# A change to a kernel

A Trainium2 kernel in Tile for eight cores. Each change is traced through the code before it is run; then its result is given, and at the end why.

## The inputs

From the reference program:

~~~python
kernel_name = 'mk_seq_preln_d1_jaxref_r4_b929b8'
~~~

The reference program's inputs, by name, type and shape, before any split over the cores:

~~~text
L0_attn_x: bfloat16 [4, 2048, 256]
L0_attn_W_in: bfloat16 [1024, 256]
L0_attn_conv_w: bfloat16 [512, 1, 4]
L0_attn_conv_b: bfloat16 [512]
L0_attn_W_x: bfloat16 [33, 512]
L0_attn_W_dt: bfloat16 [512, 1]
L0_attn_b_dt: bfloat16 [512]
L0_attn_A_log: bfloat16 [16]
L0_attn_D: bfloat16 [512]
L0_attn_W_out: bfloat16 [256, 512]
L0_ffn_w1_w: bfloat16 [1024, 256]
L0_ffn_w1_s: bfloat16 [1024]
L0_ffn_w2_w: bfloat16 [1024, 256]
L0_ffn_w2_s: bfloat16 [1024]
L0_ffn_h1_w: bfloat16 [1024, 1024]
L0_ffn_h1_s: bfloat16 [1024]
L0_ffn_h2_w: bfloat16 [1024, 1024]
L0_ffn_h2_s: bfloat16 [1024]
L0_ffn_w3_w: bfloat16 [256, 1024]
L0_ffn_w3_s: bfloat16 [256]
~~~

## The kernel

This version passes the check below. Parts that the changes do not touch are left out, as marked.

~~~python
import concourse.bass as bass
import concourse.tile as tile
from concourse import mybir
from concourse.masks import make_identity
BF = mybir.dt.bfloat16
F32 = mybir.dt.float32
ALU = mybir.AluOpType
ACTF = mybir.ActivationFunctionType
ENG = mybir.EngineType
CORES = [list(range(8))]
CHUNKS = (256, 512, 512, 512, 256)
TM = max(CHUNKS)
STARTS = tuple(sum(CHUNKS[:i]) for i in range(len(CHUNKS)))
# ... lines 14 to 31 left out
def kernel(tc, ins, outs):
    nc = tc.nc
    out = outs[0]
    x = ins["L0_attn_x"]
    pid = nc.partition_id()
    half = pid % 2
    batch = pid // 2
    with (
# ... lines 40 to 46 stand in the diff
        ident = cp.tile([128, 128], BF, name="ident")
        mhalf = cp.tile([128, 4], F32, name="mhalf")
        wn = cp.tile([128, 6, 256], BF, name="wn")
        wx = cp.tile([33, 4, 128], BF, name="wx")
        cw = cp.tile([128, 4, 4], BF, name="cw")
        cb = cp.tile([128, 4], BF, name="cb")
        wdt = cp.tile([33, 256], BF, name="wdt")
        bdt = cp.tile([128, 2], BF, name="bdt")
# ... lines 55 to 65 left out
        state = cp.tile([128, 32, 2], F32, name="state")
        warm = cp.tile([128, 1], F32, name="warm")
# ... lines 68 to 71 left out
        def load_x(c):
            T, t0 = CHUNKS[c], STARTS[c]
            xt = wp.tile([128, TM // 128, 256], BF, name="xt", tag="xt")
            nc.sync.dma_start(
                out=xt[:, : T // 128, :],
                in_=x[bass.ds(batch, 1), t0 : t0 + T, :].rearrange("o (j p) d -> p (o j) d", p=128),
            )
            xts[c] = xt
        WSPEC = (
            ("w1", 128, 256, "yall"),
            ("w2", 128, 256, "yc"),
            ("W_out", 32, 512, "yy"),
            ("h1", 128, 1024, "hh0"),
            ("h2", 128, 1024, "g1"),
            ("w3", 32, 1024, "wnat"),
        )
        wnat = {}
# ... lines 89 to 94 stand in the diff
                nc.sync.dma_start(
                    out=wn[:, 2 * i : 2 * i + 2, :],
                    in_=w_in[bass.ds(off, 256), :].rearrange("(k p) c -> p k c", p=128),
                )
            for nm, rows, cols, tag in WSPEC:
                t = wp.tile([128, 1024], BF, name="wnat", tag=tag, bufs=1)
                src = ins["L0_attn_W_out" if nm == "W_out" else f"L0_ffn_{nm}_w"]
                nc.sync.dma_start(out=t[:rows, :cols], in_=src[:, :])
                wnat[nm] = t
            nc.sync.dma_start(out=bdt[:], in_=ins["L0_attn_b_dt"][:].rearrange("(k p) -> p k", p=128))
            load_x(1)
            for i, off in enumerate((own, oth)):
                nc.gpsimd.dma_start(
                    out=cw[:, 2 * i : 2 * i + 2, :],
                    in_=ins["L0_attn_conv_w"][bass.ds(off, 256), :, :].rearrange("(k p) o t -> p k (o t)", p=128),
                )
                nc.scalar.dma_start(
# ... lines 112 to 132 stand in the diff
        def setup_weights():
            for g in range(2):
                for k in range(2):
                    pt = pm.tile([128, 3, 128], BF, name="pt", tag="m")
                    for j in range(3):
                        nc.tensor.transpose(pt[:, j, :], wn[:, 3 * g + j, 128 * k : 128 * k + 128], ident[:])
                    nc.scalar.copy(winT[:, k, 3 * g : 3 * g + 3, :], pt[:])
        def setup_wx():
            pt = pm.tile([128, 4, 64], BF, name="pt", tag="m")
            for j in range(4):
                nc.tensor.transpose(pt[:, j, :33], wx[:, j, :], ident[:33, :33])
            nc.scalar.copy(wxT[:], pt[:, :, :33])
        def setup_conv():
            nc.vector.tensor_copy(cwf[:], cw[:])
            for e in range(4):
                for k in range(4):
                    nc.vector.tensor_scalar_mul(cdiag[:, e, k, :], ident[:], cwf[:, e, k : k + 1])
            nc.vector.tensor_copy(cbf[:], cb[:])
            nc.vector.tensor_copy(bdtf[:], bdt[:])
        def setup_d():
            nc.vector.tensor_copy(dskf[:], dsk[:])
            for e in range(2):
                nc.vector.tensor_scalar_mul(ddiag[:, e, :], ident[:], dskf[:, e : e + 1])
        def setup_a():
            nc.scalar.activation(aneg[:], alog[:], ACTF.Exp)
            nc.scalar.mul(aneg[:], aneg[:], -1.0)
        NW1, NH, NW3, NWO = 256, 1024, 256, 128
        o_w1, o_w2, o_wo = 0, NW1, 2 * NW1
# ... lines 161 to 163 left out
        NTOT = o_w3 + NW3
        wall = cp.tile([128, 8, NTOT], BF, name="wall")
        def weights():
            wmine = wp.tile([128, NTOT], BF, name="wmine", tag="oall", bufs=1)
            nc.vector.tensor_copy(scf[:], sc5[:])
            offs = {"w1": o_w1, "w2": o_w2, "W_out": o_wo, "h1": o_h1, "h2": o_h2, "w3": o_w3}
            scol = {"w1": 0, "w2": 1, "h1": 2, "h2": 3, "w3": 4}
            for nm, rows, cols, _ in WSPEC:
                t = wnat[nm]
                if nm in scol:
                    j = scol[nm]
                    nc.vector.tensor_scalar_mul(t[:rows, :cols], t[:rows, :cols], scf[:rows, j : j + 1])
                else:
                    nc.vector.tensor_scalar_mul(t[:rows, :cols], t[:rows, :cols], 0.5)
                nb = cols // 128
                pt = pm.tile([128, nb, rows], BF, name="pt", tag="m")
                for j in range(nb):
                    nc.tensor.transpose(pt[:, j, :], t[:rows, 128 * j : 128 * j + 128], ident[:rows, :rows])
                off = offs[nm]
                nc.vector.tensor_copy(wmine[:, off : off + nb * rows].rearrange("p (j r) -> p j r", r=rows), pt[:])
                yield
            with tc.collective(replica_groups=CORES, shared_outs=[wall[:]], sems=1) as cc:
                (recv,) = cc.sems
                cc.remote_dma_broadcast_einops(wall[:], wmine[:], remote_sem=recv, repeat="R p f -> S p R f")
                cc.wait_inc(recv, 16, acquire=[wall[:]])
        def ln_stats(src):
            n = len(src)
            st = wp.tile([128, 4, 6], F32, name="lnst", tag="lnst")
            mv = wp.tile([128, 4, 2], F32, name="lnmv", tag="lnmv")
            rs = wp.tile([128, 4, 1], F32, name="lnrs", tag="lnrs")
# ... lines 194 to 200 left out
        def ln_pow(st, src):
            rs, p, n = st[1], src[0].shape[0], len(src)
            nc.gpsimd.tensor_tensor(rs[:p, :n, :], rs[:p, :n, :], mhalf[:p, :n].unsqueeze(2), ALU.pow)
        def ln_norm(src, dst, st):
            mv, rs = st
            p = src[0].shape[0]
            for j in range(len(src)):
                nc.vector.tensor_scalar(dst[j], src[j], mv[:p, j, 0:1], rs[:p, j, :], ALU.subtract, ALU.mult)
        class A:
            def __init__(self, c):
                self.c, self.T = c, CHUNKS[c]
            def stats(self):
                n = self.T // 128
                xt = xts.pop(self.c)
                self.src = [xt[:, j, :] for j in range(n)]
                self.st = ln_stats(self.src)
            def pow(self):
                ln_pow(self.st, self.src)
            def norm(self):
                T, n = self.T, self.T // 128
                xn = wp.tile([128, TM // 128, 256], BF, name="xn", tag="xn", bufs=1)
                ln_norm(self.src, [xn[:, j, :] for j in range(n)], self.st)
                self.xnT = wp.tile([128, 2, TM], BF, name="xnT", tag="xnT")
                pt = pm.tile([128, 2, TM], BF, name="pt", tag="m")
                for j in range(n):
                    for k in range(2):
                        nc.tensor.transpose(
                            pt[:, k, 128 * j : 128 * j + 128], xn[:, j, 128 * k : 128 * k + 128], ident[:]
                        )
                nc.scalar.copy(self.xnT[:, :, :T], pt[:, :, :T])
            def inproj(self):
                T = self.T
                self.xpad = xpad = wp.tile([128, 4, TM + 4], BF, name="xpad", tag="xpad", bufs=1)
                if self.c == 0:
                    nc.vector.memset(xpad[:, :, 0:4], 0.0)
                else:
                    nc.scalar.copy(xpad[:, :, 0:4], halo[:])
                for e in range(4):
                    pp = pm.tile([128, TM], F32, name="pp", tag="m")
# ... lines 240 to 243 left out
                    nc.scalar.copy(xpad[:, e, 4 : T + 4], pp[:, :T])
                nc.scalar.copy(halo[:], xpad[:, :, T : T + 4])
            def conv(self):
                T = self.T
                self.xc = wp.tile([128, 4, TM], BF, name="xc", tag="xc")
                for e in range(4):
                    pp = pm.tile([128, TM], F32, name="pp", tag="m")
                    for k in range(4):
                        nc.tensor.matmul(
                            pp[:, :T],
                            lhsT=cdiag[:, e, k, :],
                            rhs=self.xpad[:, e, k + 1 : k + 1 + T],
                            start=k == 0,
                            stop=k == 3,
                        )
                    nc.scalar.activation(self.xc[:, e, :T], pp[:, :T], ACTF.Silu, bias=cbf[:, e : e + 1])
            def ssm_(self):
                T = self.T
                ps = pm.tile([33, TM], F32, name="ps", tag="m")
                for e in range(4):
                    nc.tensor.matmul(
                        ps[:, :T], lhsT=wxT[:, e, :], rhs=self.xc[:, e, :T], start=e == 0, stop=e == 3
                    )
                self.ssm = ssm = wp.tile([33, TM], BF, name="ssm", tag="ssm")
                nc.scalar.copy(ssm[:, :T], ps[:, :T])
                self.bcd = dp.tile([32, T], BF, name="bcd", tag="bcd")
                nc.sync.dma_start(out=self.bcd[:, :], in_=ssm[0:32, :T])
                self.bb, self.cc = [], []
                self.bcast(0)
            def dt_(self):
                T, ssm = self.T, self.ssm
                self.dt = wp.tile([128, 2, TM + 2], BF, name="dt", tag="dt")
                nc.vector.memset(self.dt[:, :, 0:2], 1e30)
                for e in range(2):
                    pp = pm.tile([128, TM], F32, name="pp", tag="m")
                    nc.tensor.matmul(
                        pp[:, :T], lhsT=wdt[:, 128 * e : 128 * e + 128], rhs=ssm[:, :T], start=True, stop=True
                    )
                    nc.scalar.activation(self.dt[:, e, 2 : T + 2], pp[:, :T], ACTF.Softplus, bias=bdtf[:, e : e + 1])
            def bcast(self, q):
                T = self.T
                for lst, nm, r in ((self.bb, "bb", 4 * q), (self.cc, "cc_", 16 + 4 * q)):
                    dst = wp.tile([128, 4, TM], BF, name=nm, tag=nm, bufs=6 if nm == "bb" else 5)
                    nc.sync.dma_start(
                        out=dst[:, :, :T],
                        in_=self.bcd[r : r + 4, :].unsqueeze(0).to_broadcast([128, 4, T]),
                    )
                    lst.append(dst)
            def dtx_(self):
                T = self.T
                self.dtx = wp.tile([128, 2, TM], BF, name="dtx", tag="dtx")
                nc.vector.tensor_tensor(
                    self.dtx[:, :, :T], self.dt[:, :, 2 : T + 2], self.xc[:, 0:2, :T], ALU.mult
                )
        class S:
            def __init__(self, a):
                self.a, self.c, self.T = a, a.c, a.T
                self.av, self.hv = {}, {}
            def exps(self, i):
                T = self.T
                t = sp.tile([128, 4 * (TM + 2)], BF, name="a", tag="a", bufs=5)
                for d in range(2):
                    nc.scalar.activation(
                        t[:, 2 * d * (T + 2) : 2 * (d + 1) * (T + 2)].rearrange("p (e t) -> p e t", e=2),
                        self.a.dt[:, :, : T + 2],
                        ACTF.Exp,
                        scale=aneg[:, 2 * i + d : 2 * i + d + 1],
                    )
                self.av[i] = t
            def rows(self, i):
                return self.hv[i][:, : 4 * (self.T + 2)].rearrange("p (d e t) -> p d e t", d=2, e=2)
            def head(self, i):
                self.hv[i] = sp.tile([128, 4 * (TM + 2)], BF, name="h", tag="h", bufs=4)
                nc.gpsimd.tensor_copy(
                    self.rows(i)[:, :, :, 0:2].rearrange("p d e t -> p (d e) t"),
                    state[:, 4 * i : 4 * i + 4, :],
                )
            def yinit(self):
                T, a = self.T, self.a
                self.yp = yp = py.tile([128, 2, TM], F32, name="yp", tag="yp")
                for e in range(2):
                    for k in range(2):
                        nc.tensor.matmul(
# ... lines 327 to 366 stand in the diff
                    for d in range(2):
                        nc.tensor.matmul(
                            self.yp[:, e, :T], lhsT=ident[:], rhs=v[:, d, e, 2 : T + 2], start=False, stop=(i == 7 and d == 1)
                        )
                self.hv.pop(i)
            def gate_act(self):
                T = self.T
                self.th = wp.tile([128, 2, TM], F32, name="th", tag="th", bufs=1)
                nc.scalar.activation(self.th[:, :, :T], self.yp[:, :, :T], ACTF.Tanh, scale=0.5)
            def gate_mul(self):
                T, ts = self.T, self.T // 8
                self.yy = wp.tile([128, 8, 2, ts], BF, name="yy", tag="yy", bufs=1)
                for e in range(2):
                    nc.vector.scalar_tensor_tensor(
                        self.yy[:, :, e, :],
                        self.th[:, e, :T].rearrange("p (s i) -> p s i", s=8),
                        1.0,
                        self.yp[:, e, :T].rearrange("p (s i) -> p s i", s=8),
                        ALU.add,
# ... lines 386 to 393 stand in the diff
                ts, pid_ = self.ts, pid
                self.yall = wp.tile([128, 8, 2, ts], BF, name="yall", tag="yall", bufs=1)
                with tc.collective(replica_groups=CORES, shared_outs=[self.yall[:]], sems=1) as cc:
                    (recv,) = cc.sems
                    inc = cc.remote_dma_broadcast_einops(
                        self.yall[:].rearrange("p r k i -> p (r k i)"),
                        self.yy[:].rearrange("p s k i -> p (s k i)"),
                        remote_sem=recv,
                        rearrange="R p (S f) -> S p (R f)",
                    )
                    cc.wait_inc(recv, inc, acquire=[self.yall[:]])
                t0 = STARTS[self.c]
                self.xr = wp.tile([128, TM // 256, 256], BF, name="xr", tag="xr")
                for b in range(4):
                    p0, m = (b * ts) % 128, (b * ts) // 128
                    nc.sync.dma_start(out=self.xr[p0 : p0 + ts, m, :], in_=x[b, bass.ds(t0 + pid * ts, ts), :])
            def outproj(self):
                nt, rows = self.nt, self.rows
                yv = self.yall[:].rearrange("p (b h) k i -> p b h k i", h=2)
                yc = wp.tile([128, 4, 256], BF, name="yc", tag="yc", bufs=1)
                for r in range(4):
# ... lines 415 to 421 stand in the diff
                            px[:rows, m, :],
                            lhsT=yc[:, r, 128 * m : 128 * m + rows],
                            rhs=wall[:, :, o_wo + 32 * r : o_wo + 32 * r + 32],
                            start=r == 0 and m == 0,
                            stop=False,
                            skip_group_check=True,
                        )
                    nc.tensor.matmul(
                        px[:rows, m, :],
                        lhsT=ident[:rows, :rows],
                        rhs=self.xr[:rows, m, :],
# ... lines 433 to 436 left out
            def stats(self):
                self.src = [self.px[: self.rows, m, :] for m in range(self.nm)]
                self.st = ln_stats(self.src)
            def pow(self):
                ln_pow(self.st, self.src)
            def norm(self):
                nt, rows = self.nt, self.rows
                xn = wp.tile([128, TM // 256, 256], BF, name="xn2", tag="xn2", bufs=1)
                ln_norm(self.src, [xn[:rows, m, :] for m in range(self.nm)], self.st)
                self.zT = wp.tile([128, 2, 256], BF, name="zT", tag="zT", bufs=1)
                pt = pm.tile([128, 2, 256], BF, name="ptf", tag="m")
                for m in range(self.nm):
                    for k in range(2):
                        nc.tensor.transpose(
                            pt[:, k, 128 * m : 128 * m + rows],
                            xn[:rows, m, 128 * k : 128 * k + 128],
# ... lines 453 to 501 stand in the diff
                    for k in range(8):
                        nc.tensor.matmul(
                            self.px[:rows, m, :],
                            lhsT=self.src_[:, k, 128 * m : 128 * m + rows],
                            rhs=wall[:, :, o_w3 + 32 * k : o_w3 + 32 * k + 32],
                            start=False,
                            stop=k == 7,
                            skip_group_check=True,
                        )
                self.osend = wp.tile([128, nm, 256], BF, name="osend", tag="osend", bufs=1)
                nc.scalar.copy(self.osend[:rows], self.px[:rows, :nm, :])
            def finish(self):
                nm, ts, T = self.nm, self.ts, self.T
                oall = wp.tile([128, 8, nm, 256], BF, name="oall", tag="oall", bufs=1)
                with tc.collective(replica_groups=CORES, shared_outs=[oall[:]], sems=1) as cc:
                    (recv,) = cc.sems
                    inc = cc.remote_dma_broadcast_einops(
# ... lines 519 to 521 left out
                        repeat="R p f -> S p R f",
                    )
                    cc.wait_inc(recv, inc, acquire=[oall[:]])
                t0 = STARTS[self.c]
                for b in range(4):
                    p0, m = (b * ts) % 128, (b * ts) // 128
                    nc.sync.dma_start(
# ... lines 529 to 542 stand in the diff
            a = A(0)
            a.stats()
            a.pow()
            late_loads()
            setup_weights()
            a.norm()
            setup_conv()
            setup_wx()
# ... lines 551 to 728 stand in the diff
~~~

## The check

Each version is built for the chip and then run in the instruction-level simulator with its race detector on. The run must end, and the outputs must be finite and agree with the reference within bounds. A version can fail by a data race, a semaphore race, a deadlock, NaN or inf, wrong values, a read of memory that it has not written, or a refusal by the build. The simulator fills memory that was never written with NaN and refuses most reads of bytes that still belong to an earlier tile. Tile gives a tile its slot at its first write; tiles of one tag take their slots in the order in which the code first writes them, while other ready work may be reordered; a deadlock over slots is found when the kernel is built.

## Change 1, to the kernel above

~~~diff
--- before.py
+++ after.py
@@ -40,7 +40,7 @@
         tc.sbuf_pool(name="const", bufs=1) as cp,
         tc.sbuf_pool(name="work", bufs=2) as wp,
         tc.sbuf_pool(name="scan", bufs=2) as sp,
-        tc.psum_pool(name="pmisc", bufs=5) as pm,
+        tc.psum_pool(name="pmisc", bufs=4) as pm,
         tc.psum_pool(name="py", bufs=1) as py,
         tc.tile_pool(name="dram", bufs=2, space=bass.MemoryType.DRAM) as dp,
     ):
@@ -89,6 +89,12 @@
         sc5 = cp.tile([128, 5], BF, name="sc5")
         scf = cp.tile([128, 5], F32, name="scf")
         def setup_loads():
+            nc.vector.memset(sc5[:], 0.0)
+            nc.vector.memset(wdt[:], 0.0)
+            nc.vector.memset(mhalf[:], -0.5)
+            nc.vector.memset(state[:], 0.0)
+            nc.vector.memset(warm[:], 0.0)
+            make_identity(nc, ident[:])
             load_x(0)
             w_in = ins["L0_attn_W_in"]
             for i, off in enumerate((own, oth, 512 + half * 256)):
@@ -112,21 +118,15 @@
                     out=wx[:, 2 * i : 2 * i + 2, :],
                     in_=ins["L0_attn_W_x"][:, bass.ds(off, 256)].rearrange("r (k p) -> r k p", p=128),
                 )
-            for j, (nm, rows) in enumerate((("w1", 128), ("w2", 128), ("h1", 128), ("h2", 128), ("w3", 32))):
-                nc.scalar.dma_start(out=sc5[:rows, j : j + 1], in_=ins[f"L0_ffn_{nm}_s"][:].unsqueeze(1))
-            nc.vector.memset(mhalf[:], -0.5)
-            nc.vector.memset(state[:], 0.0)
-            nc.vector.memset(warm[:], 0.0)
-            nc.vector.memset(sc5[:], 0.0)
-            nc.vector.memset(wdt[:], 0.0)
             nc.scalar.activation(warm[:], warm[:], ACTF.Silu)
-            make_identity(nc, ident[:])
         def late_loads():
             for i, off in enumerate((own, oth)):
                 nc.gpsimd.dma_start(
                     out=cb[:, 2 * i : 2 * i + 2],
                     in_=ins["L0_attn_conv_b"][bass.ds(off, 256)].rearrange("(k p) -> p k", p=128),
                 )
+            for j, (nm, rows) in enumerate((("w1", 128), ("w2", 128), ("h1", 128), ("h2", 128), ("w3", 32))):
+                nc.gpsimd.dma_start(out=sc5[:rows, j : j + 1], in_=ins[f"L0_ffn_{nm}_s"][:].unsqueeze(1))
             nc.gpsimd.dma_start(out=wdt[32:33, :], in_=ins["L0_attn_W_dt"][:, :].rearrange("e o -> o e"))
             nc.gpsimd.dma_start(out=dsk[:], in_=ins["L0_attn_D"][:].rearrange("(k p) -> p k", p=128))
             nc.gpsimd.dma_start(out=alog[:], in_=ins["L0_attn_A_log"][:].unsqueeze(0).to_broadcast([128, 16]))
@@ -327,40 +327,31 @@
                             yp[:, e, :T], lhsT=winT[:, k, 4 + e, :], rhs=a.xnT[:, k, :T], start=k == 0, stop=False
                         )
                     nc.tensor.matmul(yp[:, e, :T], lhsT=ddiag[:, e, :], rhs=a.xc[:, e, :T], start=False, stop=False)
-            def scan(self, i, mid=None, split=False):
+            def inputs(self, i):
                 T, q, r = self.T, i // 2, 2 * (i % 2)
-                a, h, v = self.av.pop(i), self.hv[i], self.rows(i)
                 nc.vector.tensor_tensor(
-                    v[:, :, :, 2 : T + 2],
+                    self.rows(i)[:, :, :, 2 : T + 2],
                     self.a.bb[q][:, r : r + 2, :T].unsqueeze(2).to_broadcast([128, 2, 2, T]),
                     self.a.dtx[:, :, :T].unsqueeze(1).to_broadcast([128, 2, 2, T]),
                     ALU.mult,
                 )
-                if mid and not split:
-                    mid()
-                cuts = (0, 2, 4) if split else (0, 4)
-                for r0, r1 in zip(cuts, cuts[1:]):
-                    w = slice(r0 * (T + 2), r1 * (T + 2))
-                    nc.vector.tensor_tensor_scan(h[:, w], a[:, w], h[:, w], 0.0, ALU.mult, ALU.add)
-                    if mid and split and r0 == 0:
-                        mid()
-            def outc(self, i, mid=None):
+            def scan(self, i, d):
+                w = slice(2 * d * (self.T + 2), 2 * (d + 1) * (self.T + 2))
+                a, h = self.av[i], self.hv[i]
+                nc.vector.tensor_tensor_scan(h[:, w], a[:, w], h[:, w], 0.0, ALU.mult, ALU.add)
+            def outc(self, i, d):
                 T, q, r = self.T, i // 2, 2 * (i % 2)
                 v = self.rows(i)
                 if STARTS[self.c] + T < 2048:
                     nc.gpsimd.tensor_copy(
-                        state[:, 4 * i : 4 * i + 4, 1:2],
-                        v[:, :, :, T + 1 : T + 2].rearrange("p d e t -> p (d e) t"),
-                    )
-                for d in range(2):
-                    nc.gpsimd.tensor_tensor(
-                        v[:, d, :, 2 : T + 2],
-                        v[:, d, :, 2 : T + 2],
-                        self.a.cc[q][:, r + d, :T].unsqueeze(1).to_broadcast([128, 2, T]),
-                        ALU.mult,
-                    )
-                    if mid and d == 0:
-                        mid()
+                        state[:, 4 * i + 2 * d : 4 * i + 2 * d + 2, 1:2], v[:, d, :, T + 1 : T + 2]
+                    )
+                nc.gpsimd.tensor_tensor(
+                    v[:, d, :, 2 : T + 2],
+                    v[:, d, :, 2 : T + 2],
+                    self.a.cc[q][:, r + d, :T].unsqueeze(1).to_broadcast([128, 2, T]),
+                    ALU.mult,
+                )
             def dsum(self, i):
                 T, v = self.T, self.rows(i)
                 for e in range(2):
@@ -386,8 +377,8 @@
                         ALU.mult,
                     )
         class F:
-            def __init__(self, s, tag="px"):
-                self.c, self.T, self.yy, self.tag = s.c, s.T, s.yy, tag
+            def __init__(self, s):
+                self.c, self.T = s.c, s.T
                 self.ts, self.nt = self.T // 8, self.T // 2
                 self.nm, self.rows = max(1, self.nt // 128), min(128, self.nt)
             def send(self):
@@ -415,7 +406,7 @@
                     nc.vector.tensor_copy(
                         yc[:, r, :nt].rearrange("p (b i) -> p b i", b=4), yv[:, :, r // 2, r % 2, :]
                     )
-                self.px = px = py.tile([128, TM // 256, 256], F32, name="px", tag=self.tag)
+                self.px = px = py.tile([128, TM // 256, 256], F32, name="px", tag="px", bufs=2)
                 for m in range(self.nm):
                     for r in range(4):
                         nc.tensor.matmul(
@@ -453,49 +444,50 @@
                             ident[:rows, :rows],
                         )
                 nc.scalar.copy(self.zT[:, :, :nt], pt[:, :, :nt])
-            def glu(self):
+            def glu_pe(self, o, w):
+                nt, off = self.nt, (o_w1, o_w2)[w]
+                if o == 0 and w == 0:
+                    self.sg = wp.tile([128, 8, 256], BF, name="sg", tag="hh0", bufs=1)
+                    self.z2 = wp.tile([128, 8, 256], BF, name="z2", tag="g1", bufs=1)
+                pz = pm.tile([128, 2, 256], F32, name="pz", tag="m")
+                for q in range(2):
+                    for k in range(2):
+                        nc.tensor.matmul(
+                            pz[:, q, :nt],
+                            lhsT=wall[:, o + q, off + 128 * k : off + 128 * k + 128],
+                            rhs=self.zT[:, k, :nt],
+                            start=k == 0,
+                            stop=k == 1,
+                        )
+                return pz
+            def glu_act(self, o, w, pz):
+                if w == 0:
+                    nc.scalar.activation(self.sg[:, o : o + 2, : self.nt], pz[:, :, : self.nt], ACTF.Silu)
+                else:
+                    nc.scalar.copy(self.z2[:, o : o + 2, : self.nt], pz[:, :, : self.nt])
+            def gmul(self):
                 nt = self.nt
-                self.sg = wp.tile([128, 8, 256], BF, name="sg", tag="hh0", bufs=1)
-                self.z2 = wp.tile([128, 8, 256], BF, name="z2", tag="g1", bufs=1)
-                for o in range(0, 8, 2):
-                    for dst, off in ((self.sg, o_w1), (self.z2, o_w2)):
-                        pz = pm.tile([128, 2, 256], F32, name="pz", tag="m")
-                        for q in range(2):
-                            for k in range(2):
-                                nc.tensor.matmul(
-                                    pz[:, q, :nt],
-                                    lhsT=wall[:, o + q, off + 128 * k : off + 128 * k + 128],
-                                    rhs=self.zT[:, k, :nt],
-                                    start=k == 0,
-                                    stop=k == 1,
-                                )
-                        if dst is self.sg:
-                            nc.scalar.activation(dst[:, o : o + 2, :nt], pz[:, :, :nt], ACTF.Silu)
-                        else:
-                            nc.scalar.copy(dst[:, o : o + 2, :nt], pz[:, :, :nt])
-            def gmul(self):
-                v = slice(0, 8)
-                nc.vector.tensor_tensor(
-                    self.z2[:, v, : self.nt], self.z2[:, v, : self.nt], self.sg[:, v, : self.nt], ALU.mult
-                )
+                nc.vector.tensor_tensor(self.z2[:, :, :nt], self.z2[:, :, :nt], self.sg[:, :, :nt], ALU.mult)
                 self.src_ = self.z2
-            def hid(self, l):
+            def hid_pe(self, l, o2):
                 nt, off = self.nt, (o_h1, o_h2)[l]
-                dst = wp.tile([128, 8, 256], BF, name=f"hh{l}", tag=("hh0", "g1")[l], bufs=1)
-                for o2 in range(4):
-                    pz = pm.tile([128, 2, 256], F32, name="pz", tag="m")
-                    for q in range(2):
-                        for k in range(8):
-                            nc.tensor.matmul(
-                                pz[:, q, :nt],
-                                lhsT=wall[:, 2 * o2 + q, off + 128 * k : off + 128 * k + 128],
-                                rhs=self.src_[:, k, :nt],
-                                start=k == 0,
-                                stop=k == 7,
-                            )
-                    nc.scalar.activation(dst[:, 2 * o2 : 2 * o2 + 2, :nt], pz[:, :, :nt], ACTF.Gelu)
-                    yield
-                self.src_ = dst
+                if o2 == 0:
+                    self.dst = wp.tile([128, 8, 256], BF, name=f"hh{l}", tag=("hh0", "g1")[l], bufs=1)
+                pz = pm.tile([128, 2, 256], F32, name="pz", tag="m")
+                for q in range(2):
+                    for k in range(8):
+                        nc.tensor.matmul(
+                            pz[:, q, :nt],
+                            lhsT=wall[:, 2 * o2 + q, off + 128 * k : off + 128 * k + 128],
+                            rhs=self.src_[:, k, :nt],
+                            start=k == 0,
+                            stop=k == 7,
+                        )
+                return pz
+            def hid_act(self, o2, pz):
+                nc.scalar.activation(
+                    self.dst[:, 2 * o2 : 2 * o2 + 2, : self.nt], pz[:, :, : self.nt], ACTF.Gelu
+                )
             def w3(self):
                 rows, nm = self.rows, self.nm
                 for m in range(nm):
@@ -529,14 +521,161 @@
                         out=out[b, t0 : t0 + T, :].rearrange("(r i) d -> i r d", r=8),
                         in_=oall[p0 : p0 + ts, :, m, :],
                     )
-        def run(gen, k=None):
-            while k is None or k > 0:
+        col = 0.00052
+        class Clock:
+            now, pe_, act_, pool_, table = 0.0, 0.0, 0.0, 0.0, "exp"
+            def dve(self, cost):
+                self.now += cost
+                return self.now
+            def pe(self, cols):
+                self.pe_ = max(self.pe_, self.now) + cols * col
+                return self.pe_ + 0.2
+            def act(self, cost, table=None, ready=0.0):
+                if table and table != self.table and not (table == "tanh" and self.table in ("exp", "gelu")):
+                    self.table = "exp" if table == "tanh" else table
+                    cost += 1.28
+                self.act_ = max(self.act_, self.now, ready) + cost
+                return self.act_ + 0.2
+            def pool(self, cost):
+                self.pool_ = max(self.pool_, self.now) + cost
+                return self.pool_ + 0.15
+        ck = Clock()
+        streams = []
+        def start(gen, at=0.0):
+            streams.append([at, len(streams), gen])
+        def pump():
+            while True:
+                due = [s for s in streams if s[0] <= ck.now]
+                if not due:
+                    return
+                step = min(due, key=lambda s: (s[0], s[1]))
                 try:
-                    next(gen)
+                    step[0] = next(step[2])
                 except StopIteration:
-                    return
-                if k is not None:
-                    k -= 1
+                    streams.remove(step)
+        done = {}
+        def stream_a(a):
+            T = a.T
+            n4 = T // 128
+            a.stats()
+            ck.dve(0.41 * n4 + 0.1)
+            r = ck.pool(0.25 * n4)
+            a.pow()
+            yield r
+            a.norm()
+            ck.dve(0.27 * n4)
+            ck.pe(2 * T)
+            yield ck.act(0.1 + 2 * T * 0.00083) - 0.5
+            a.inproj()
+            ck.pe(8 * T)
+            r = ck.act(0.2 + 4 * (0.07 + T * 0.00083))
+            yield r - 0.8
+            if a.c + 1 < len(CHUNKS):
+                load_x(a.c + 1)
+            a.conv()
+            ck.pe(16 * T)
+            r = ck.act(4 * (0.15 + T * 0.00083), "silu")
+            r = max(r, ck.pe_ + 1)
+            yield r - 0.5
+            a.ssm_()
+            ck.pe(4 * T)
+            yield ck.act(0.07 + T * 0.00083) - 0.2
+            a.dt_()
+            ck.pe(2 * T)
+            r = ck.act(2 * (0.15 + T * 0.00083), "softplus")
+            a.ready = True
+            while done.get((a.c - 1, 0), 0) == 0:
+                yield ck.now + 0.1
+            yield r
+            a.dtx_()
+            ck.dve(0.06 + T * 0.0011)
+            a.full = True
+            for q in (1, 2, 3):
+                while q > 1 and not done.get((a.c - 1, 2 * q - 3)):
+                    yield ck.now + 0.1
+                a.bcast(q)
+                yield ck.now + 0.1
+        def stream_out(s, i):
+            T = s.T
+            for d in range(2):
+                s.outc(i, d)
+                r = ck.pool(0.25 + T * 0.00405)
+                if d == 0:
+                    yield r - 0.4
+            done[(s.c, i)] = True
+            while not s.started:
+                yield ck.now + 0.1
+            yield r - 0.3
+            while s.summed < i:
+                yield ck.now + 0.1
+            s.dsum(i)
+            ck.pe(4 * T)
+            s.summed += 1
+        def stream_f(s):
+            T = s.T
+            nt = T // 2
+            f = F(s)
+            while s.summed < 8:
+                yield ck.now + 0.1
+            s.gate_act()
+            r = ck.act(0.15 + T * 0.00166, "tanh", ck.pe_ + 0.2)
+            yield r
+            s.gate_mul()
+            s.gated = True
+            f.yy = s.yy
+            ck.dve(2 * (0.07 + T * 0.00104))
+            r = ck.pool(0.1)
+            f.send()
+            yield r + 1.6 + T * 0.0015
+            f.outproj()
+            ck.dve(0.5)
+            yield ck.pe(1280 * f.nm) + 0.1
+            f.stats()
+            ck.dve(0.41 * f.nm + 0.1)
+            r = ck.pool(0.3 + 0.2 * f.nm)
+            f.pow()
+            yield r
+            f.norm()
+            ck.dve(0.45 * f.nm)
+            r = ck.pe(256 * f.nm)
+            yield ck.act(0.1 + nt * 0.00166) - 0.3
+            lag = None
+            for o in (0, 2, 4, 6):
+                for w in range(2):
+                    pz = f.glu_pe(o, w)
+                    r = ck.pe(4 * nt)
+                    if lag:
+                        f.glu_act(*lag)
+                        ck.act(0.1 + nt * 0.00166, "silu" if lag[1] == 0 else None)
+                    lag = (o, w, pz)
+                    yield ck.pe_ - 0.3
+            f.glu_act(*lag)
+            yield max(r, ck.act(0.1 + nt * 0.00166))
+            f.gmul()
+            ck.dve(0.06 + nt * 0.0042)
+            for l in range(2):
+                lag = None
+                for o2 in range(4):
+                    pz = f.hid_pe(l, o2)
+                    r = ck.pe(16 * nt)
+                    if lag:
+                        f.hid_act(*lag)
+                        ck.act(0.1 + nt * 0.00166, "gelu")
+                    lag = (o2, pz)
+                    yield ck.pe_ - 0.5
+                f.hid_act(*lag)
+                r = ck.act(0.1 + nt * 0.00166, "gelu", r)
+                f.src_ = f.dst
+                yield r - 0.3
+            f.w3()
+            ck.pe(2048 * f.nm)
+            r = ck.act(0.1 + f.nm * 0.22, None, ck.pe_ + 0.2)
+            yield r
+            f.finish()
+        def drain(cond):
+            while not cond():
+                ck.now = max(ck.now, min(s[0] for s in streams))
+                pump()
         n = len(CHUNKS)
         with tc.manual_schedule():
             setup_loads()
@@ -551,178 +690,63 @@
             a.inproj()
             a.conv()
             w = weights()
-            run(w, 3)
+            run = lambda k: [next(w, None) for _ in range(k)]
+            run(3)
             a.ssm_()
-            run(w, 3)
+            run(3)
             for q in (1, 2, 3):
                 a.bcast(q)
             setup_d()
             a.dt_()
-            run(w)
+            run(1)
             a.dtx_()
-            s = S(a)
+            a.ready = a.full = True
             setup_a()
-            s.head(0)
-            for i in range(3):
-                s.exps(i)
-            f_old = s_old = None
-            for c in range(n - 1):
-                more = c + 2 < n
-                nxt = A(c + 1)
-                f = None
-                if f_old:
-                    f_old.w3()
-                s.head(1)
-                s.scan(0)
-                if s_old:
-                    s_old.outc(7)
-                s.exps(3)
-                if s_old:
-                    s_old.dsum(7)
-                    s_old.gate_act()
-                nxt.stats()
-                s.head(2)
-                s.scan(1, s_old.gate_mul if s_old else None)
-                if s_old:
-                    f = F(s_old)
-                def mid1():
-                    nxt.pow()
-                    if f:
-                        f.send()
-                s.outc(0, mid1)
-                s.yinit()
-                s.dsum(0)
-                s.exps(4)
-                nxt.norm()
-                if f:
-                    f.outproj()
-                s.head(3)
-                s.scan(2, f.stats if f else None, split=True)
-                s.outc(1, f.pow if f else None)
-                if f_old:
-                    f_old.finish()
-                if more:
-                    load_x(c + 2)
-                nxt.inproj()
-                s.exps(5)
-                s.dsum(1)
-                if f:
-                    f.norm()
-                s.head(4)
-                s.scan(3)
-                s.outc(2)
-                nxt.conv()
-                s.dsum(2)
-                if f:
-                    f.glu()
-                s.head(5)
-                s.scan(4)
-                if f:
-                    f.gmul()
-                s.outc(3)
-                nxt.ssm_()
-                nxt.dt_()
-                s.dsum(3)
-                s.exps(6)
-                s.exps(7)
-                ns = S(nxt)
-                ns.exps(0)
-                if f:
-                    g1 = f.hid(0)
-                    run(g1, 2)
-                nxt.bcast(1)
-                s.head(6)
-                s.scan(5)
-                s.outc(4)
-                s.dsum(4)
-                nxt.dtx_()
-                if f:
-                    run(g1)
-                ns.exps(1)
-                nxt.bcast(2)
-                s.head(7)
-                s.scan(6)
-                s.outc(5)
-                s.dsum(5)
-                if f:
-                    g2 = f.hid(1)
-                    run(g2, 2)
-                nxt.bcast(3)
-                ns.head(0)
-                s.scan(7)
-                s.outc(6)
-                s.dsum(6)
-                if f:
-                    run(g2)
-                ns.exps(2)
-                s_old, s, f_old = s, ns, f
-            f_old.w3()
-            s.head(1)
-            s.scan(0)
-            s_old.outc(7)
-            s.exps(3)
-            s_old.dsum(7)
-            s_old.gate_act()
-            s.head(2)
-            s.scan(1)
-            s.outc(0)
-            s.exps(4)
-            s.head(3)
-            s.scan(2, s_old.gate_mul)
-            f = F(s_old)
-            s.outc(1, f.send)
-            f_old.finish()
-            s.yinit()
-            s.dsum(0)
-            s.dsum(1)
-            s.exps(5)
-            s.head(4)
-            s.scan(3)
-            s.outc(2)
-            s.dsum(2)
-            s.exps(6)
-            f.outproj()
-            s.head(5)
-            s.scan(4, f.stats, split=True)
-            s.outc(3, f.pow)
-            s.dsum(3)
-            s.exps(7)
-            f.norm()
-            f.glu()
-            s.head(6)
-            s.scan(5)
-            s.outc(4)
-            s.dsum(4)
-            s.head(7)
-            s.scan(6)
-            s.outc(5)
-            s.dsum(5)
-            f.gmul()
-            g1 = f.hid(0)
-            run(g1, 1)
-            s.scan(7)
-            s.outc(6)
-            s.dsum(6)
-            s.outc(7)
-            run(g1, 2)
-            s.dsum(7)
-            s.gate_act()
-            run(g1)
-            s.gate_mul()
-            g = F(s, "yp")
-            g.send()
-            g2 = f.hid(1)
-            run(g2, 3)
-            g.outproj()
-            g.stats()
-            g.pow()
-            run(g2)
-            f.w3()
-            g.norm()
-            f.finish()
-            g.glu()
-            g.gmul()
-            run(g.hid(0))
-            run(g.hid(1))
-            g.w3()
-            g.finish()
+            chunks = [S(a)]
+            for c in range(1, n):
+                nx = A(c)
+                nx.ready = nx.full = False
+                chunks.append(S(nx))
+            for s in chunks:
+                s.started = s.gated = False
+                s.summed = 0
+            todo = [(s, i) for s in chunks for i in range(8)]
+            made = 0
+            chunks[0].head(0)
+            for g, (s, i) in enumerate(todo):
+                T = s.T
+                if i == 0:
+                    drain(lambda: getattr(s.a, "full"))
+                    if s.c + 1 < n:
+                        start(stream_a(chunks[s.c + 1].a), ck.now)
+                if made < g + 2:
+                    while made < min(len(todo), g + 5) and todo[made][0].a.ready:
+                        p, j = todo[made]
+                        p.exps(j)
+                        ck.act(2 * (0.18 + p.T * 0.00166), "exp")
+                        made += 1
+                    if made <= g:
+                        raise AssertionError("no decay factors")
+                if g + 1 < len(todo):
+                    p, j = todo[g + 1]
+                    p.head(j)
+                    ck.pool(0.13)
+                pump()
+                s.inputs(i)
+                ck.dve(0.07 + T * 0.0021)
+                pump()
+                s.scan(i, 0)
+                ck.dve(0.06 + T * 0.00417)
+                pump()
+                s.scan(i, 1)
+                ck.dve(0.06 + T * 0.00417)
+                if not s.started and (s.c == 0 or chunks[s.c - 1].gated):
+                    s.yinit()
+                    ck.pe(6 * T)
+                    s.started = True
+                start(stream_out(s, i), ck.now)
+                if i == 7:
+                    start(stream_f(s), ck.now)
+            while streams:
+                ck.now = max(ck.now, min(t[0] for t in streams))
+                pump()
~~~

### Trace

1. Hunks in order.
 - `pmisc` goes from 5 to 4 buffers.
 - Five memsets and `make_identity` move ahead of the loads; the `sc5` DMAs move to `late_loads` on GpSimd.
 - `scan`/`outc` split into `inputs`, `scan(i, d)`, `outc(i, d)`; `av` is no longer popped.
 - `F` loses its tag argument; `px` gets `bufs=2`.
 - `glu`/`hid` split into `_pe` and `_act` halves; a `pz` stays unread across a yield. `sg`/`hh0` keep tag `hh0`, `z2`/`hh1` keep tag `g1`, all `bufs=1`.
 - The fixed order becomes a build-time clock (`ck`) with generators per chunk: `stream_a`, `stream_out`, `stream_f`.

2. PSUM banks. `pm` takes 4. `yp` is [128,2,512] F32, 4 KiB, 2 banks. `px` is [128,2,256] F32, 1 bank, times 2. The sum is 8, exactly what the Trainium skill's PSUM page gives per partition.

3. Setup. Is `sc5` loaded before use? The memset now comes before the DMAs of `late_loads`, and `weights()` reads `sc5` after them, so the scales survive. `wdt` is memset before its row-32 DMA. `ident` is made before `setup_weights`. `weights` has six yields and `run(3)`, `run(3)`, `run(1)` makes seven `next` calls, so the collective is traced. Nothing unwritten is read here.

4. Scan operands. `w` for d is `2d(T+2)..2(d+1)(T+2)`, the same two halves as the old split, and the 1e30 pad columns restart each row as before. The state copy is `[128,2,1]` to `[128,2,1]`. Tag `a`: with `made` at most g+5, tiles g to g+4 are live, 5 of 5 slots, and the scans of g-1 are already traced.

5. Tag `h`, 4 slots. At trip g, `p.head(j)` for g+1 needs the tile of g-3 released by `dsum`. GpSimd would block itself if a half of `outc(g-3)` were traced after that head. T=512: a half costs 2.32 on the pool clock, a trip 5.53; d=0 goes out at the first pump after the trip, d=1 by the end of the next trip. That precedes the head. At a chunk boundary `dsum` waits for `started`; a head may then stand before its releasing `dsum` in the trace, but that `dsum` is on TensorE and depends on earlier GpSimd work, `gate_act` and `gate_mul`, so it is a stall and no cycle is shown.

6. Tag `cc_`, 5 slots. `bcast(2)` waits only for `done[(c-1, 1)]`, although the second tile of the current chunk is read until `outc(3)`. SP may block there; `outc(3)` needs only `bb`/`cc_` tiles loaded earlier. This closes as a stall.

7. Tag `hh0`, 1 slot. Can two `stream_f` overlap so that a later chunk's `sg` is written before the earlier chunk's `hh0` is done with? Nothing in `stream_f` waits for the previous `stream_f`; only `s.summed < 8` is awaited. For a 512 chunk followed by another, the next scan lasts over 44, about the length of one F, so F(c) ends before F(c+1) reaches glu. The last pair differs: chunk 4 has T=256, a trip of 0.61 + 2 x 1.13 = 2.86.

8. Run the clock from the end of chunk 3 as t=0.
 - F(3): `outc(7)` halves at 0 and 2.9, `dsum(7)` at 5.7, `gate_act` at 6.3, `gate_mul` at 8.6, `send`, then due at about 13.3; `outproj` about 14.4, `stats` about 16.6, `norm` about 19.8.
 - Its first `glu_pe` is near 21.4. Only three pumps occur per trip, so five of eight glu steps are traced by the end of chunk 4, near 26.5. The rest run to about 28.5; `gmul` brings `now` to about 29.6.
 - `hid_pe(0, .)`: each costs 16 x 256 x 0.00052 = 2.13, so layer 0 lasts to about 38.8, and layer 1's four steps fall near 39, 41, 43 and 45 or later.

9. F(4) starts at 26.5. `outc(7)` halves finish on the pool clock near 29.3, `dsum(7)` near 29.5, `gate_act` about 30, `gate_mul` about 31, `send` due near 33.5. `outproj` queues behind one `hid_pe`, giving about 37; `stats`, `pow` and `norm` bring it to about 39. `glu_pe(0,0)` is traced near 39, and near 41 `glu_pe(0,1)` followed by `glu_act(0,0,pz)`. That is about 4 units ahead of F(3)'s `hid_pe(1, 3)`.

10. What the order means. `glu_act` writes `self.sg[:, o : o + 2, ...]` first, so F(4)'s `sg` needs the only `hh0` slot. It belongs to F(3)'s `dst` of layer 0, now `f.src_`, read by `hid_pe(1, 0..3)`. The release needs all four on TensorE.

11. Could TensorE run ahead and release it? The four layer-1 groups each need a `pz` from the 4 `m` slots. F(4) holds two (`(0,0)`, `(0,1)`), and F(3) holds the lag of layer 1. Its acts not yet traced, `hid_act`, sit behind `glu_act` on ScalarE, whose queue the Trainium skill's PSUM page calls strict FIFO. With 4 slots, two F(4) tiles leave two for F(3): at most two un-acted groups fit, and `hid_pe(1, 3)` cannot start unless an earlier one was acted. Two or more later groups remain at t about 41, so the chain is: ScalarE `glu_act` waits for `hid_pe(1, 3)`, which waits for a `pz`, which waits for `hid_act` behind `glu_act`.

12. Does a small timing error undo it? If F(4) reached glu earlier, during F(3)'s layer 0, `sg` would still wait for later TensorE reads. It closes only if F(4) is about 4 later or F(3) that much faster. Tag `g1` has the same shape: F(4)'s `z2` contends with F(3)'s `hh1`. If the builder could reorder ScalarE work freely, the cycle could loosen; `tc.manual_schedule()` suggests that order holds, though its rules are not among the printed lines.

13. Weighing: banks, setup and scan splitting hold. The one strong fault is the overlap of the last two F streams over single-slot tags, with a cycle through ScalarE order and `pm` slots; it would be met at build time, before any data is wrong. The clock sums are approximate, with a margin of a few units. The forecast is a deadlock.

Verdict before the run: it deadlocks (chance of passing: 27 in 100).

### Result

The version deadlocked.

~~~text
concourse.bass_interp.DeadlockException: Deadlock detected!
Tile sg_1816 (needed by I-1856, InstActivation from kernel.py::465) is waiting for a slot of tag 'hh0' of pool 'work' (bufs=1); all of that tag's slots are held by hh0_1531.
Tile pz_1882 (needed by I-1883, InstMatmult from kernel.py::455) is waiting for a slot of tag 'm' of pool 'pmisc' (bufs=4); all of that tag's slots are held by pz_1818, pz_1830, pz_1851, pz_1857.
Tile h_1948 (needed by I-1949, InstTensorCopy from kernel.py::317) is waiting for a slot of tag 'h' (without tag= or offset=, a tile's tag is its name) of pool 'scan' (bufs=4); all of that tag's slots are held by h_1755, h_1779, h_1849, h_1922.
If the tiles on a line above must be live at the same time, raise bufs= for their tag or give some of them another tag.
Core 0, ins I-1874, InstActivation from kernel.py::488 deadlocked waiting for instruction I-1856, InstActivation from kernel.py::465 to start in instruction I-1874
Core 0, ins I-1884, InstMatmult from kernel.py::455 deadlocked waiting for instruction I-1883, InstMatmult from kernel.py::455 to start in instruction I-1884
Core 0, ins I-1885, InstMatmult from kernel.py::455 deadlocked waiting for instruction I-1884, InstMatmult from kernel.py::455 to start in instruction I-1885
Core 0, ins I-1887, InstTensorCopy from kernel.py::467 deadlocked waiting for instruction I-1874, InstActivation from kernel.py::488 to start in instruction I-1887
Core 0, ins I-1892, InstMatmult from kernel.py::479 deadlocked waiting for instruction I-1883, InstMatmult from kernel.py::455 to start in instruction I-1892
Core 0, ins I-1892, InstMatmult from kernel.py::479 deadlocked waiting for instruction I-1886, InstMatmult from kernel.py::455 to start in instruction I-1892
Core 0, ins I-1893, InstMatmult from kernel.py::479 deadlocked waiting for instruction I-1892, InstMatmult from kernel.py::479 to start in instruction I-1893
[cut]
~~~

## Trying a fix

Steps 10 and 11 found it: I-1856, the `glu_act` of `sg_1816`, waits for `hh0_1531`; `hid_act` I-1874 stands behind it; `pz_1818`, `pz_1830`, `pz_1851`, `pz_1857` fill tag `m`. The later `h_1948` shows heads outstanding, so an earlier pair than the last collides. The message is cut.

~~~diff
--- before.py
+++ after.py
@@ -625,8 +625,13 @@
             f.yy = s.yy
             ck.dve(2 * (0.07 + T * 0.00104))
+            while s.c > 0 and chunks[s.c - 1].stage < 1:
+                yield ck.now + 0.1
             r = ck.pool(0.1)
             f.send()
             yield r + 1.6 + T * 0.0015
+            while s.c > 0 and chunks[s.c - 1].stage < 2:
+                yield ck.now + 0.1
             f.outproj()
+            s.stage = 1
             ck.dve(0.5)
             yield ck.pe(1280 * f.nm) + 0.1
@@ -640,4 +645,6 @@
             r = ck.pe(256 * f.nm)
             yield ck.act(0.1 + nt * 0.00166) - 0.3
+            while s.c > 0 and chunks[s.c - 1].stage < 3:
+                yield ck.now + 0.1
             lag = None
             for o in (0, 2, 4, 6):
@@ -653,4 +660,5 @@
             yield max(r, ck.act(0.1 + nt * 0.00166))
             f.gmul()
+            s.stage = 2
             ck.dve(0.06 + nt * 0.0042)
             for l in range(2):
@@ -669,4 +677,5 @@
                 yield r - 0.3
             f.w3()
+            s.stage = 3
             ck.pe(2048 * f.nm)
             r = ck.act(0.1 + f.nm * 0.22, None, ck.pe_ + 0.2)
@@ -710,5 +719,5 @@
             for s in chunks:
                 s.started = s.gated = False
-                s.summed = 0
+                s.summed = s.stage = 0
             todo = [(s, i) for s in chunks for i in range(8)]
             made = 0
~~~

Each `glu_pe` now follows the previous chunk's `w3`, so both last readers of `hh0` and `g1` stand ahead of the new tiles. The two other waits keep `yall`, `zT` and both `px` slots in order as streams lag. `gated` is set before any wait, so `yinit` is not held back, and no memory is added. Remaining risk: a late `gate_mul` near the four `h` slots, or a fault in the tail that the deadlock hid. Chance of passing: 64 in 100.

The patched version passed the check.

The pass confirms that order between neighbouring `stream_f` generators clears the deadlock, for the check; the patched version was not run on a chip. The patch cures the fault and keeps the clock. It gives up overlap of one chunk's GLU with its predecessor's hidden layers. The waits before `f.send()` and `f.outproj()` answer hazards that no message showed; no run tested a wait alone, so the need for those two is unproven.

## Why change 1 failed

The deciding rule, from message and code: a tile gets its slot only when the holder is released. Here the release rests on work queued behind the waiter, on ScalarE directly and on TensorE through the `m` slots. Before the change the fixed order protected these lines: `f_old.w3()` preceded `f.glu()`, and at the end `f.w3()` preceded `g.glu()`.

On a chip. The build stops while the instructions are being ordered, so no program exists and nothing reaches a chip.

The trace in hindsight. Steps 10 and 11 decided it: one `hh0` slot, in-order ScalarE, and `m` slots split between two streams. The pair is another one.

Step 7 is false where it leaves only the last pair at risk. `stream_f` of the last chunk starts after every `head` has been traced, yet a `head` was still to come when the streams met. "F(c) ends before F(c+1) reaches glu" fails for that pair. Step 7 weighed its length against the scan without the three pumps a trip that step 8 applies to chunk 4. Steps 8 and 9 therefore time a pair that the run did not report; whether it too would stick was not run.

The `g1` conflict of step 12 is closed in the patched version by the same wait on `w3`. Step 12's doubt about reordering is answered for this run: the cycle held.

To carry over. When a fixed issue order becomes independent generators, check for each tag whose slots two generators may want at once whether a line, not a time estimate, puts the last reader of the tile that must give up its slot ahead of the next tile's first write. Where no line does, follow the engine queues and shared PSUM slots between them: the wait is only a stall if the release needs nothing that stands behind the waiter, and a deadlock if it does.
